# A change to a kernel

A Trainium2 kernel in Tile for eight cores. Each change is traced through the code before it is run; then its result is given, and at the end why.

## The inputs

From the reference program:

~~~python
kernel_name = 'mk_decoder_postln_d1_seqx_r4_506d6e'
~~~

The reference program's inputs, by name, type and shape, before any split over the cores:

~~~text
x: bfloat16 [32, 128, 256]
ctx_1024: bfloat16 [32, 128, 256]
L0_attn_W_xproj: bfloat16 [96, 256]
L0_attn_W_dt: bfloat16 [256, 64]
L0_attn_b_dt: bfloat16 [256]
L0_attn_A_log: bfloat16 [256, 16]
L0_xattn_Wq: bfloat16 [256, 256]
L0_xattn_Wk: bfloat16 [256, 256]
L0_xattn_Wv: bfloat16 [256, 256]
L0_xattn_Wo: bfloat16 [256, 256]
L0_xattn_ln_gamma: bfloat16 [256]
L0_xattn_ln_beta: bfloat16 [256]
L0_ffn_Wg: bfloat16 [256, 8]
L0_ffn_W1: bfloat16 [8, 256, 1024]
L0_ffn_b1: bfloat16 [8, 1024]
L0_ffn_W2: bfloat16 [8, 1024, 256]
L0_ffn_b2: bfloat16 [8, 256]
~~~

## The kernel

This version passes the check below. Parts that the changes do not touch are left out, as marked.

~~~python
import contextlib
import itertools
import concourse.bass as bass
import concourse.tile as tile
from concourse import mybir
BF = mybir.dt.bfloat16
F32 = mybir.dt.float32
ALU = mybir.AluOpType
ACT = mybir.ActivationFunctionType
AX = mybir.AxisListType
ALL = ("core_a", "core_b", "hbm")
GROUPS = [list(range(8))]
P = 128
NB = 4
D = 256
NS = 16
NH = 16
NE = 8
FF = 1024
KTOP = 1024
EPS = 1e-5
def input_shard_spec():
    return {
        "x": (ALL, None, None),
        "ctx_1024": (ALL, None, None),
    }
def kernel(tc: tile.TileContext, ins: dict, outs: list) -> None:
    nc = tc.nc
    with contextlib.ExitStack() as st:
        build(tc, nc, ins, outs[0], st)
def build(tc, nc, ins, out, st):
    ET = mybir.EngineType
    pid = nc.sync.partition_id()
    pid_v = nc.vector.partition_id()
    cp = st.enter_context(tc.sbuf_pool(name="const", bufs=1))
    wp = st.enter_context(tc.sbuf_pool(name="work", bufs=2))
    sp = st.enter_context(tc.sbuf_pool(name="small", bufs=4))
    dp = st.enter_context(tc.tile_pool(name="dram", bufs=1, space=bass.MemoryType.DRAM))
    ps = st.enter_context(tc.psum_pool(name="ps", bufs=2))
    man = contextlib.ExitStack()
    man.enter_context(tc.manual_schedule(engines={ET.PE, ET.Activation, ET.DVE, ET.Pool, ET.SP}))
    def psum_dbx():
        return ps.tile([P, 512], F32, name="dbx", tag="dbx", bufs=3)
    def psum_y():
        return ps.tile([P, 256], F32, name="yacc", tag="yacc", bufs=1)
    def psum_big():
        return ps.tile([P, 512], F32, name="big", tag="big", bufs=3)
    def psum_sm(shape, dt=F32):
        return ps.tile(shape, dt, name="sm", tag="sm", bufs=1)
    ones = cp.tile([P, P], BF, name="ones")
    nc.vector.memset(ones[:], 1.0)
    ident = cp.tile([P, P], BF, name="ident")
    nc.gpsimd.affine_select(
        out=ident[:], in_=ones[:], compare_op=ALU.is_equal, fill=0.0, base=0, pattern=[[-1, P]], channel_multiplier=1
    )
    def transpose(dst, src, n):
        nc.tensor.transpose(dst, src, ident[0:n, 0:n])
    warm = ps.tile([P, P], F32, name="warm", tag="yacc", bufs=1)
    for _ in range(28):
        nc.tensor.matmul(warm[:], ones[:], ones[:], start=True, stop=True)
    x_g = [cp.tile([P, 2, D], BF, name=f"x_sb{g}") for g in range(2)]
    x_sb = [x_g[b // 2][:, b % 2] for b in range(NB)]
    xr = ins["x"][:].rearrange("b t d -> t b d")
    wx_n = cp.tile([96, D], BF, name="wx_n")
    nc.scalar.dma_start(out=wx_n[:], in_=ins["L0_attn_W_xproj"][:])
    nc.sync.dma_start(out=x_g[0][:], in_=xr[:, 0:2])
    wdt_n = cp.tile([P, 2, 64], BF, name="wdt_n")
    nc.scalar.dma_start(out=wdt_n[:], in_=ins["L0_attn_W_dt"][:].rearrange("(k p) r -> p k r", p=P))
    alog = cp.tile([P, 2, NS], BF, name="alog")
    nc.sync.dma_start(out=alog[:], in_=ins["L0_attn_A_log"][:].rearrange("(k p) n -> p k n", p=P))
    vec_n = cp.tile([6, P], BF, name="vec_n")
# ... lines 72 to 75 left out
    c_sb = cp.tile([P, NB, D], BF, name="c_sb")
    nc.sync.dma_start(out=c_sb[:], in_=ins["ctx_1024"][:].rearrange("b t d -> t b d"))
    w_n = {}
    for nm in ("Wk", "Wv", "Wq", "Wo"):
        w_n[nm] = cp.tile([P, 2, D], BF, name="n_" + nm)
    def load_w(nm):
        nc.sync.dma_start(out=w_n[nm][:], in_=ins["L0_xattn_" + nm][:].rearrange("(k p) d -> p k d", p=P))
    negA = cp.tile([P, 2, NS], F32, name="negA")
    nc.scalar.activation(negA[:], alog[:], ACT.Exp)
    wxT = cp.tile([P, 2, 96], BF, name="wxT")
# ... lines 86 to 89 left out
    xT = cp.tile([P, 2, NB, P], BF, name="xT")
# ... lines 91 to 96 left out
    wdtT = cp.tile([64, 2, P], BF, name="wdtT")
# ... lines 98 to 103 left out
    vT = cp.tile([P, 6], F32, name="vT")
    nc.vector.tensor_copy(vT[:], vT_ps[:])
    xTf = xT[:].rearrange("p k b l -> p k (b l)")
    dtl = cp.tile([64, NB * P], BF, name="dtl")
    pl = psum_big()
# ... lines 109 to 112 left out
    delta_t = [cp.tile([P, NB, P], BF, name=f"delta{dt}") for dt in range(2)]
# ... lines 114 to 120 left out
    def act_e(*args, **kw):
        return nc.scalar.activation(*args, **kw).ins
# ... lines 123 to 126 left out
    b_tok = cp.tile([P, NB, NS], BF, name="b_tok")
# ... lines 128 to 131 left out
    cT = cp.tile([16, NB, P], BF, name="cT")
    nc.vector.tensor_copy(cT[:].rearrange("n b l -> n (b l)"), pc[0:16, :])
    u = [cp.tile([P, D], BF, name=f"u{b}") for b in range(NB)]
    c_dram = dp.tile([NB, NS, P], BF, name="c_dram")
    bdiag = [[None] * 4 for _ in range(NB)]
    def make_u(b):
        t = psum_sm([P, D], BF)
        for dt in range(2):
            transpose(t[:, dt * P : (dt + 1) * P], delta[b // 2][dt][:, b % 2, :], P)
        nc.vector.tensor_tensor(u[b][:], t[:], x_sb[b], ALU.mult)
    def make_bdiag(b, c, eng):
        bd = wp.tile([P, 4, P], BF, name="bdiag", tag="bdiag", bufs=8)
        bsrc = b_tok[:, b, c * 4 : c * 4 + 4].unsqueeze(2).to_broadcast([P, 4, P])
        if eng is nc.gpsimd:
            nc.gpsimd.affine_select(
                out=bd[:], in_=bsrc, compare_op=ALU.is_equal, fill=0.0, base=0, pattern=[[0, 4], [-1, P]], channel_multiplier=1
            )
        else:
            eng.tensor_tensor(bd[:], ident[:].unsqueeze(1).to_broadcast([P, 4, P]), bsrc, ALU.mult)
        bdiag[b][c] = bd
    a_t = {}
    def make_a_tile(g, dt, c):
        a = cp.tile([P, 2, 4, P], BF, name="a", tag=f"a{dt}{c}")
        nc.gpsimd.memset(a[:, :, :, 0:1], 0.0)
        a_t[g, dt, c] = a
    def exp_a(g, dt, n):
        act_e(
            a_t[g, dt, n // 4][:, :, n % 4, 1:P],
            delta[g][dt][:, :, 1:P],
            ACT.Exp,
            scale=negA[:, dt, n : n + 1],
        )
# ... lines 164 to 176 left out
    def load_cbc(b):
        cb = cp.tile([P, NS * P], BF, name="c_bc", tag="cbc", bufs=2)
        nc.sync.dma_start(
            out=cb[:], in_=c_dram[b].rearrange("n l -> (n l)").unsqueeze(0).to_broadcast([P, NS * P])
        )
        c_bc.append(cb)
# ... lines 183 to 189 left out
    wg = cp.tile([P, 2, NE], BF, name="wg")
    nc.sync.dma_start(out=wg[:], in_=ins["L0_ffn_Wg"][:].rearrange("(k p) e -> p k e", p=P))
    wgc = cp.tile([P, 2, 1], BF, name="wgc")
# ... lines 193 to 195 left out
    b1_n = cp.tile([64, P], BF, name="b1_n")
    nc.sync.dma_start(out=b1_n[:], in_=ins["L0_ffn_b1"][:].rearrange("e (f p) -> (e f) p", p=P))
    b2_sb = cp.tile([NE, D], BF, name="b2_sb")
# ... lines 199 to 201 left out
    for e in range(NE):
        t1 = cp.tile([P, 2, FF], BF, name=f"w1_{e}")
        nc.sync.dma_start(out=t1[:], in_=ins["L0_ffn_W1"][e].rearrange("(k p) f -> p k f", p=P))
        t2 = cp.tile([P, 8, D], BF, name=f"w2_{e}")
# ... lines 206 to 211 left out
    hm = cp.tile([P, 8], BF, name="hm")
# ... lines 213 to 218 left out
    qsc = cp.tile([P, 4], F32, name="qsc")
    nc.gpsimd.tensor_scalar(qsc[:], vT[:, 2:6], 0.25, None, ALU.mult)
    iota_p = cp.tile([P, 1], F32, name="iota_p")
    nc.gpsimd.iota(iota_p[:], pattern=[[0, 1]], base=0, channel_multiplier=1, allow_small_or_imprecise_dtypes=True)
    nhalf = cp.tile([P, 1], F32, name="nhalf")
    nc.gpsimd.memset(nhalf[:], -0.5)
    eps_t = cp.tile([P, 1], F32, name="eps_t")
    nc.gpsimd.memset(eps_t[:], EPS)
    last_exp = [None]
    def ln_stats(src, late=False):
        stt = sp.tile([P, 6], F32, name="bnst")
        nc.vector.bn_stats(stt[:], src)
        mv = sp.tile([P, 2], F32, name="bnmv")
        nc.vector.bn_aggr(mv[:], stt[:])
        rs = sp.tile([P, 2], F32, name="rstd")
        if late:
            nc.gpsimd.tensor_scalar(rs[:, 1:2], mv[:, 1:2], EPS, None, ALU.add)
            nc.gpsimd.tensor_tensor(rs[:, 0:1], rs[:, 1:2], nhalf[:], ALU.pow)
        else:
            act_e(rs[:, 1:2], mv[:, 1:2], ACT.Ln, bias=eps_t[:])
            last_exp[0] = act_e(rs[:, 0:1], rs[:, 1:2], ACT.Exp, scale=-0.5)
        return mv, rs
    def ln_nmr(mr):
        mv, rs = mr
        nm = sp.tile([P, 2], F32, name="nm")
        nc.scalar.activation(nm[:, 1:2], mv[:, 0:1], ACT.Copy, scale=-1.0)
        nc.scalar.activation(nm[:, 0:1], nm[:, 1:2], ACT.Copy, scale=rs[:, 0:1])
        return nm
    def ln_apply_act(dst, src, mr, nm):
        nc.scalar.activation(dst, src, ACT.Identity, scale=mr[1][:, 0:1], bias=nm[:, 0:1])
    def ln_apply(dst, src, mr):
        mv, rs = mr
        nc.vector.tensor_scalar(dst, src, mv[:, 0:1], rs[:, 0:1], ALU.subtract, ALU.mult)
    wT = {}
    def make_wT(nm):
        wT[nm] = cp.tile([P, 2, D], BF, name="T_" + nm)
        t = psum_big()[:].bitcast(BF).rearrange("p (k d) -> p k d", k=4)[:, 0:2]
        for ki in range(2):
            for ko in range(2):
                transpose(t[:, ki, ko * P : (ko + 1) * P], w_n[nm][:, ko, ki * P : (ki + 1) * P], P)
        nc.vector.tensor_copy(wT[nm][:], t)
    kmask = {}
    v_aug = {}
    def kv(b):
# ... lines 263 to 265 left out
        cTb = wp.tile([P, 2, P], BF, name="cTb")
        nc.scalar.copy(cTb[:], t[:])
        yield
        pk = psum_big()
        for k in range(2):
            nc.tensor.matmul(pk[:, 0:D], cTb[:, k], wT["Wk"][:, k], start=(k == 0), stop=(k == 1))
        for k in range(2):
            nc.tensor.matmul(pk[:, D : 2 * D], cTb[:, k], wT["Wv"][:, k], start=(k == 0), stop=(k == 1))
        yield
        mr = ln_stats(pk[:, 0:D], late=(b == 3))
        nm = ln_nmr(mr) if b == 2 else None
        va = cp.tile([P, NH, 17], BF, name=f"vaug{b}")
        nc.gpsimd.memset(va[:, :, 16:17], 1.0)
        vcopy = nc.vector.tensor_copy if b < 2 else nc.scalar.copy
        vcopy(va[:, :, 0:16], pk[:, D : 2 * D].rearrange("p (h d) -> p h d", h=NH))
        v_aug[b] = va
        yield
        kn = wp.tile([P, D], BF, name="kn")
        if b == 2:
            ln_apply_act(kn[:], pk[:, 0:D], mr, nm)
        else:
            ln_apply(kn[:], pk[:, 0:D], mr)
        t = psum_sm([P, 2, P], BF)
        for k in range(2):
            transpose(t[:, k], kn[:, k * P : (k + 1) * P], P)
        kT = wp.tile([P, 2, P], BF, name="kT", bufs=2)
        if b < 2:
            yield
        for k in range(2):
            if b < 2:
                nc.vector.tensor_scalar(
                    kT[:, k], t[:, k], vT[:, 2 + k : 3 + k], vT[:, 4 + k : 5 + k], ALU.mult, ALU.add
                )
            else:
                nc.scalar.activation(
                    kT[:, k], t[:, k], ACT.Identity, scale=vT[:, 2 + k : 3 + k], bias=vT[:, 4 + k : 5 + k]
                )
        if b >= 2:
            yield
        km = cp.tile([P, 2, 8, P], BF, name="kmask", bufs=2)
        kmask[b] = km
        def mask_part(k, q):
            nc.gpsimd.tensor_tensor(
                km[:, k, q * 4 : q * 4 + 4],
                kT[:, k].unsqueeze(1).to_broadcast([P, 4, P]),
                hm[:, q * 4 : q * 4 + 4].unsqueeze(2).to_broadcast([P, 4, P]),
                ALU.mult,
            )
        mask_part(0, 0)
# ... lines 315 to 320 left out
    for i in range(2):
        nm_t = cp.tile([P, P], BF, name=f"negm{i}")
        nc.gpsimd.memset(nm_t[:], 0.0)
        negm.append(nm_t)
    x2m12 = cp.tile([P, 2, D], BF, name="x2m12")
    x2m0 = cp.tile([P, D], BF, name="x2m0")
    x2m3 = cp.tile([P, D], BF, name="x2m3")
    x2m = [x2m0[:], x2m12[:, 0], x2m12[:, 1], x2m3[:]]
    xm = [cp.tile([P, 2, P], BF, name=f"xm{b}") for b in range(NB)]
    x2T = [cp.tile([P, 2, P], BF, name=f"x2T{b}") for b in range(NB)]
    pys = {}
    pd = {}
    def dbx(j):
        b, dt, ng = j // 8, (j % 8) // 4, j % 4
        pd[j] = psum_dbx()
        nc.tensor.matmul(
            pd[j][:],
            u[b][:, dt * P : (dt + 1) * P],
            bdiag[b][ng][:].rearrange("p n l -> p (n l)"),
            start=True,
            stop=True,
        )
    hcs = {}
    def ymm(b, q):
        dt, g2 = q // 2, q % 2
        if q == 0:
            pys[b] = psum_y()
            nc.tensor.matmul(pys[b][:], ident[:], x_sb[b], start=True, stop=True)
        for n in range(8):
            nc.tensor.matmul(
                pys[b][:, dt * P : (dt + 1) * P],
                hcs[b, q][:, n * P : (n + 1) * P],
                ident[:],
                start=False,
                stop=(g2 == 1 and n == 7),
                skip_group_check=True,
            )
    POOL_HC = {(b, q) for b in range(3) for q in (0, 1, 2)} | {(3, 0)}
    def stage1(b):
        for q in range(4):
            dt, g2 = q // 2, q % 2
            h = wp.tile([P, 8 * P], BF, name="h", bufs=2)
            for g in range(2):
                j = b * 8 + q * 2 + g
                nc.vector.tensor_tensor_scan(
# ... lines 366 to 368 left out
                    0.0,
                    ALU.mult,
                    ALU.add,
                )
                if 0 < j < 30:
                    dbx(j + 2)
                if g == 0:
                    hc = wp.tile([P, 8 * P], BF, name="hc", bufs=3)
# ... lines 377 to 380 left out
                if (b, q) in POOL_HC:
                    nc.gpsimd.tensor_tensor(
                        hc[:, sl], h[:, sl], c_bc[b][:, g2 * 1024 + g * 512 : g2 * 1024 + (g + 1) * 512], ALU.mult
                    )
                elif g == 1:
                    nc.vector.tensor_tensor(hc[:], h[:], c_bc[b][:, g2 * 1024 : (g2 + 1) * 1024], ALU.mult)
                yield
        ymm(b, 2)
        ymm(b, 3)
        yield
    def attention(b):
        x1 = wp.tile([P, D], BF, name="x1")
        mr = ln_stats(pys[b][:], late=(b >= 2))
        nm = ln_nmr(mr) if 3 > b >= 1 else None
        yield
        if 3 > b >= 1:
            ln_apply_act(x1[:], pys[b][:], mr, nm)
        else:
            ln_apply(x1[:], pys[b][:], mr)
        t = psum_sm([P, 2, P], BF)
        for k in range(2):
            transpose(t[:, k], x1[:, k * P : (k + 1) * P], P)
        x1T = wp.tile([P, 2, P], BF, name="x1T")
        nc.scalar.copy(x1T[:], t[:])
        pq = psum_big()[:, 0:D]
        for k in range(2):
            nc.tensor.matmul(pq, x1T[:, k], wT["Wq"][:, k], start=(k == 0), stop=(k == 1))
        yield
        mr = ln_stats(pq, late=(b >= 2))
        nm = ln_nmr(mr) if 3 > b >= 1 else None
        yield
        qn = wp.tile([P, D], BF, name="qn")
        if 3 > b >= 1:
            ln_apply_act(qn[:], pq, mr, nm)
        else:
            ln_apply(qn[:], pq, mr)
        t = psum_sm([P, 2, P], BF)
        for k in range(2):
            transpose(t[:, k], qn[:, k * P : (k + 1) * P], P)
        qT = wp.tile([P, 2, P], BF, name="qT")
        for k in range(2):
            nc.scalar.activation(
                qT[:, k], t[:, k], ACT.Identity, scale=qsc[:, k : k + 1], bias=qsc[:, 2 + k : 3 + k]
            )
        mx = sp.tile([P, NH], F32, name="mx")
        def smax(c):
            s_ps = psum_big()
            nc.tensor.matmul(
                s_ps[:],
                qT[:, c // 2],
                kmask[b][:, c // 2, (c % 2) * 4 : (c % 2) * 4 + 4, :].rearrange("p h k -> p (h k)"),
                start=True,
                stop=True,
            )
            return s_ps
        def smax2(c, s_ps):
            nc.vector.tensor_reduce(
                mx[:, c * 4 : (c + 1) * 4], s_ps[:].rearrange("p (h k) -> p h k", h=4), AX.X, ALU.max
            )
# ... lines 440 to 450 left out
        smax2(3, s3)
        ngm = negm[b % 2]
        nc.vector.tensor_scalar(ngm[:, 0:NH], mx[:], -1.0, None, ALU.mult)
        t = psum_sm([P, P], BF)
        transpose(t[:], ngm[:], P)
        mT = wp.tile([P, P], BF, name="mT")
        nc.scalar.copy(mT[:], t[:])
        ats_ = {}
        def st_exp(c):
            st_ps = psum_big()
            for hh in range(4):
                h = c * 4 + hh
                o = st_ps[:, hh * P : (hh + 1) * P]
                nc.tensor.matmul(o, kmask[b][:, c // 2, h % 8, :], qT[:, c // 2], start=True, stop=False)
                nc.tensor.matmul(o, ident[:, h : h + 1].to_broadcast([P, P]), mT[:], start=False, stop=True)
            at = wp.tile([P, 512], BF, name="at", bufs=2)
            act_e(at[:], st_ps[:], ACT.Exp)
            ats_[c] = at
# ... lines 469 to 471 left out
        yield
        pctx = psum_big()[:, 0 : NH * 17].rearrange("p (h d) -> p h d", h=NH)
        def ctx(c):
            for hh in range(4):
                h = c * 4 + hh
                nc.tensor.matmul(
                    pctx[:, h, :], ats_[c][:, hh * P : (hh + 1) * P], v_aug[b][:, h, :], start=True, stop=True
                )
# ... lines 480 to 487 left out
        rc = sp.tile([P, NH, 1], F32, name="rc")
        nc.vector.reciprocal(rc[:], pctx[:, :, 16:17])
        cn = wp.tile([P, NH, 16], BF, name="cn")
        nc.vector.tensor_tensor(cn[:], pctx[:, :, 0:16], rc[:].to_broadcast([P, NH, 16]), ALU.mult)
        t = psum_sm([P, 2, P], BF)
        cnf = cn[:].rearrange("p h d -> p (h d)")
        for k in range(2):
            transpose(t[:, k], cnf[:, k * P : (k + 1) * P], P)
        cnT = wp.tile([P, 2, P], BF, name="cnT")
        nc.scalar.copy(cnT[:], t[:])
        po = psum_big()[:, 0:D]
        nc.tensor.matmul(po, ident[:], x1[:], start=True, stop=False)
        for k in range(2):
            nc.tensor.matmul(po, cnT[:, k], wT["Wo"][:, k], start=False, stop=(k == 1))
        yield
        mr = ln_stats(po, late=(b >= 1))
        nm = ln_nmr(mr) if 3 > b >= 1 else None
        yield
        x2 = wp.tile([P, D], BF, name="x2")
        if 3 > b >= 1:
            ln_apply_act(x2[:], po, mr, nm)
        else:
            ln_apply(x2[:], po, mr)
        t = psum_sm([P, 2, P], BF)
        for k in range(2):
            transpose(t[:, k], x2[:, k * P : (k + 1) * P], P)
        nc.scalar.copy(x2T[b][:], t[:])
        gather_x2(b)
        yield
    wgr = cp.tile([P, 2, P], BF, name="wgr")
    rng = cp.tile([P, 1], F32, name="rng")
    b1T = cp.tile([P, 64], F32, name="b1T")
    phalf = cp.tile([P, 1], F32, name="phalf")
    nc.gpsimd.memset(phalf[:], 0.5)
    NR = 3
    steps = [cp.tile([P, 1], F32, name=f"step{r}") for r in range(NR)]
    lom = [cp.tile([P, 1], F32, name=f"lom{r}") for r in range(NR)]
    tpre = [cp.tile([P, 1], F32, name=f"tpre{r}") for r in range(NR)]
    tp = [cp.tile([P, 1], F32, name=f"tp{r}") for r in range(NR)]
    lo = [cp.tile([P, 1], F32, name=f"lo{r}") for r in range(NR + 1)]
    def setup():
        nc.gpsimd.tensor_copy(wgr[:], wgc[:].to_broadcast([P, 2, P]))
        yield
        pn = psum_sm([P, 65])
        for k in range(2):
            nc.tensor.matmul(pn[:, 0:1], wgr[:, k], wgc[:, k], start=(k == 0), stop=(k == 1))
        nc.scalar.activation(rng[:], pn[:, 0:1], ACT.Copy, bias=1e-20)
        nc.gpsimd.tensor_tensor(rng[:], rng[:], phalf[:], ALU.pow)
        for r in range(NR):
            nc.gpsimd.tensor_scalar(steps[r][:], rng[:], R2 / (128.0 ** (r + 1)), None, ALU.mult)
        nc.gpsimd.tensor_scalar(lo[0][:], rng[:], -R2 / 2, None, ALU.mult)
        nc.gpsimd.tensor_tensor(tp[0][:], iota_p[:], steps[0][:], ALU.mult)
        nc.gpsimd.tensor_tensor(tp[0][:], tp[0][:], lo[0][:], ALU.add)
        yield
        t = psum_sm([P, 64], BF)
        transpose(t[:], b1_n[:], 64)
        nc.scalar.copy(b1T[:], t[:])
        yield
    R2 = 32.0 * 1.02
    s_all = [cp.tile([P, 2, 512], F32, name=f"s_all{b}") for b in range(NB)]
    s_loc = [cp.tile([P, NE], F32, name=f"s_loc{b}") for b in range(NB)]
    ev = {}
    junk = cp.tile([P, 1024], mybir.dt.uint8, name="junk")
    junk2 = cp.tile([P, 1024], BF, name="junk2")
    cnt0 = cp.tile([P, 5], F32, name="cnt0")
    def gather_x2(b):
        ev[b] = wp.tile([P, 8, 2 * P], BF, name="ev", tag="ev", bufs=2)
        with tc.collective(replica_groups=GROUPS, shared_outs=[ev[b][:]], sems=1) as cc:
            inc = cc.remote_dma_broadcast_einops(
                ev[b][:],
                x2T[b][:].rearrange("p k t -> p (k t)"),
                remote_sem=cc.sems[0],
                repeat="R p f -> S p R f",
            )
            cc.wait_inc(cc.sems[0], inc, acquire=[ev[b][:]], expected_ns=3500)
    def logits(b, count=False):
        for half in range(2):
            pr = psum_big()
            for k in range(2):
                nc.tensor.matmul(
                    pr[:].rearrange("p (r t) -> p r t", r=4),
                    wgr[:, k],
                    ev[b][:, half * 4 : (half + 1) * 4, k * P : (k + 1) * P],
                    start=(k == 0),
                    stop=(k == 1),
                )
            nc.scalar.copy(s_all[b][:, half], pr[:])
            if count:
                nc.vector.tensor_scalar(
                    junk[:, 0:512], pr[:], tp[0][:, 0:1], 0.0, ALU.is_ge, ALU.add, accum_out=cnt0[:, 3 + half : 4 + half]
                )
    def mix(b):
        for k in range(2):
            nc.vector.tensor_copy(
                xm[b][:, k].rearrange("p (r t) -> p r t", r=8), ev[b][:, :, bass.ds(pid_v * 16 + k * P, 16)]
            )
        yield
        t = psum_sm([P, 2, P], BF)
        for k in range(2):
            transpose(t[:, k], xm[b][:, k], P)
        nc.scalar.copy(x2m[b], t[:].rearrange("p k t -> p (k t)"))
        pl = psum_sm([P, NE])
        for k in range(2):
            nc.tensor.matmul(pl[:], xm[b][:, k], wg[:, k], start=(k == 0), stop=(k == 1))
        yield
        nc.vector.tensor_copy(s_loc[b][:], pl[:])
        yield
    o_sb = {}
    def make_o(b):
        o = cp.tile([P, NE, D], BF, name=f"o{b}")
        o_sb[b] = [o[:, e] for e in range(NE)]
    ffn_psum = [psum_big]
    def psum_ffn():
        return ffn_psum[0]()
    def ffn_single(b):
        make_o(b)
        prev = None
        pend = []
        def flush():
            while pend:
                dst, po = pend.pop()
                nc.scalar.copy(dst, po[:, 0:D])
        def l1(e, hf, hid):
            ph = psum_ffn()
            for f4 in range(4):
                f = hf * 4 + f4
                for k in range(2):
                    nc.tensor.matmul(
                        ph[:, f4 * P : (f4 + 1) * P],
                        w1[e][:, k, f * P : (f + 1) * P],
                        xm[b][:, k],
                        start=(k == 0),
                        stop=(k == 1),
                    )
            for f4 in range(4):
                f = hf * 4 + f4
                nc.scalar.activation(
                    hid[:, f], ph[:, f4 * P : (f4 + 1) * P], ACT.Gelu, bias=b1T[:, e * 8 + f : e * 8 + f + 1]
                )
        def l2(e, hid):
            po = psum_ffn()
            for f in range(8):
                nc.tensor.matmul(po[:, 0:D], hid[:, f], w2[e][:, f], start=(f == 0), stop=(f == 7))
            pend.append((o_sb[b][e], po))
        for e in range(NE):
            hid = wp.tile([P, 8, P], BF, name="hid", bufs=2)
            l1(e, 0, hid)
            flush()
            yield
            l1(e, 1, hid)
            if prev is not None:
                l2(*prev)
            prev = (e, hid)
            yield
        flush()
        l2(*prev)
        yield
        flush()
        yield
    thr = cp.tile([P, NE, 1], F32, name="thr")
    def count(dst, b, r):
        nc.vector.tensor_scalar(
            junk[:],
            s_all[b][:].rearrange("p h t -> p (h t)"),
            tp[r][:, 0:1],
            0.0,
            ALU.is_ge,
            ALU.add,
            accum_out=dst,
        )
    def thr_pre(r):
        nc.vector.tensor_tensor(lom[r][:], lo[r][:], steps[r][:], ALU.subtract)
        if r + 1 < NR:
            nc.vector.scalar_tensor_tensor(tpre[r][:], iota_p[:], steps[r + 1][:, 0:1], lom[r][:], ALU.mult, ALU.add)
    def thr_counts(r):
        cd = cp.tile([P, 2], F32, name=f"cd{r}")
        sg = cp.tile([P, 2], F32, name=f"sg{r}")
        for i, b in enumerate((2, 3)):
            nc.scalar.activation(
                junk2[:],
                s_all[b][:].rearrange("p h t -> p (h t)"),
                ACT.Sign,
                scale=-1.0,
                bias=tp[r][:],
                accum_out=sg[:, i : i + 1],
            )
        for i in range(2):
            count(cd[:, i : i + 1], i, r)
        thr_pre(r)
        return cd, sg
    def thr_end(r, cnts):
        cs = cp.tile([P, 1], F32, name=f"cs{r}")
        ind = cp.tile([P, 1], BF, name=f"ind{r}")
        if r == 0:
            nc.vector.tensor_reduce(cs[:], cnt0[:], AX.X, ALU.add)
            nc.vector.tensor_scalar(ind[:], cs[:], float(KTOP) - 0.5, None, ALU.is_ge)
        else:
            cd, sg = cnts
            c2 = cp.tile([P, 2], F32, name=f"cc{r}")
            nc.vector.scalar_tensor_tensor(c2[:], sg[:], -0.5, cd[:], ALU.mult, ALU.add, accum_out=cs[:])
            nc.vector.tensor_scalar(ind[:], cs[:], float(KTOP) - 0.5 - 1024.0, None, ALU.is_ge)
        pj = psum_sm([P, 1])
        nc.tensor.matmul(pj[:], ones[:], ind[:], start=True, stop=True)
        if r + 1 < NR:
            nc.vector.scalar_tensor_tensor(
                tp[r + 1][:], pj[:], steps[r][:, 0:1], tpre[r][:], ALU.mult, ALU.add
            )
        nc.vector.scalar_tensor_tensor(lo[r + 1][:], pj[:], steps[r][:, 0:1], lom[r][:], ALU.mult, ALU.add)
    gm = cp.tile([P, NB, NE], F32, name="gm")
    gmb = cp.tile([P, NB, NE], BF, name="gmb")
    gt = cp.tile([P, NB, NE], F32, name="gt")
    msk = cp.tile([P, NB, NE], F32, name="msk")
    def thresholds():
        with tc.collective(replica_groups=GROUPS, shared_outs=[thr[:]], sems=1) as cc:
            inc = cc.remote_dma_broadcast_einops(
                thr[:], lo[NR][:], remote_sem=cc.sems[0], repeat="R p f -> S p R f"
            )
            cc.wait_inc(cc.sems[0], inc, acquire=[thr[:]], expected_ns=600)
    def gate_vals(b):
        nc.scalar.activation(gt[:, b], s_loc[b][:], ACT.Tanh, scale=0.5)
        nc.vector.tensor_scalar(gt[:, b], gt[:, b], 0.5, 0.5, ALU.mult, ALU.add)
    def gates():
        for b in (1, 2, 3, 0):
            nc.vector.tensor_tensor(msk[:, b], s_loc[b][:], thr[:].rearrange("p e o -> p (e o)"), ALU.is_ge)
        nc.vector.tensor_tensor(gm[:], gt[:], msk[:], ALU.mult)
        nc.vector.tensor_copy(gmb[:], gm[:])
    NSP = 3
    upper = cp.tile([P, P], BF, name="upper")
# ... lines 716 to 718 left out
    iota_s = cp.tile([P, P], BF, name="iota_s")
# ... lines 720 to 722 left out
    posm = cp.tile([P, NSP, NE], F32, name="posm")
    cnt_i = cp.tile([1, 1], mybir.dt.int32, name="cnt_i")
    def ranks():
        mskb = cp.tile([P, NB, NE], BF, name="mskb")
        nc.vector.tensor_copy(mskb[:], msk[:])
        pr = psum_sm([P, 4, NE])
        nc.tensor.matmul(pr[:, 0:3], upper[:], mskb[:, 1:4], start=True, stop=True)
        nc.tensor.matmul(
            pr[:, 1:3], ones[:], mskb[:, 1:2].to_broadcast([P, 2, NE]), start=False, stop=True, skip_group_check=True
        )
        nc.tensor.matmul(pr[:, 2:3], ones[:], mskb[:, 2:3], start=False, stop=True, skip_group_check=True)
        nc.vector.tensor_tensor(posm[:], pr[:, 0:3], msk[:, 1:4], ALU.mult)
        pc = psum_sm([P, NE])
        for b in range(1, 4):
            nc.tensor.matmul(pc[:], ones[:], mskb[:, b], start=(b == 1), stop=(b == 3))
        cm = cp.tile([P, 1], F32, name="cm")
# ... lines 739 to 741 left out
    def acc_start():
        a12 = psum_dbx()
        a3 = psum_y()
        accs.extend([a12[:, 0:D], a12[:, D : 2 * D], a3[:]])
        nc.tensor.matmul(a12[:], ident[:], x2m12[:].rearrange("p b d -> p (b d)"), start=True, stop=True)
        nc.tensor.matmul(a3[:], ident[:], x2m3[:], start=True, stop=True)
        for i in range(NSP):
            b = i + 1
            t = psum_sm([NE, P], BF)
            transpose(t[:], gmb[:, b], P)
            gmT = wp.tile([NE, P], BF, name="gmT")
            nc.vector.tensor_copy(gmT[:], t[:])
            nc.tensor.matmul(accs[i], gmT[:], b2_sb[:], start=False, stop=True, skip_group_check=True)
    def sparse_pass(r, hook=None):
        if r == 0:
            pos = posm
        else:
            pos = cp.tile([P, NSP, NE], F32, name=f"posm{r}")
            nc.vector.tensor_scalar(pos[:], posm[:], -128.0 * r, None, ALU.add)
        for e in range(NE):
            if hook is not None and e == 4:
                hook()
            pt = wp.tile([P, NSP, P], BF, name="pt", bufs=2)
            for i in range(NSP):
                nc.vector.tensor_scalar(pt[:, i], iota_s[:], pos[:, i, e : e + 1], None, ALU.is_equal)
            pg = psum_dbx()
            for k in range(2):
                for i in range(NSP):
                    nc.tensor.matmul(
                        pg[:, k * P : (k + 1) * P],
                        x2m[i + 1][:, k * P : (k + 1) * P],
                        pt[:, i],
                        start=(i == 0),
                        stop=(i == NSP - 1),
                    )
            for i in range(NSP):
                nc.tensor.matmul(
                    pg[:, 256:257], pt[:, i], gmb[:, i + 1, e : e + 1], start=(i == 0), stop=(i == NSP - 1)
                )
            xe = wp.tile([P, 2, P], BF, name="xe")
            nc.scalar.copy(xe[:].rearrange("p k t -> p (k t)"), pg[:, 0:256])
            gs = sp.tile([P, 1], F32, name="gs")
            nc.vector.tensor_copy(gs[:], pg[:, 256:257])
            tp = psum_sm([P, NSP, P], BF)
            for i in range(NSP):
                transpose(tp[:, i], pt[:, i], P)
            ptT = wp.tile([P, NSP, P], BF, name="ptT")
            nc.vector.tensor_copy(ptT[:], tp[:])
            hid = wp.tile([P, 8, P], BF, name="hid", bufs=2)
            for hf in range(2):
                ph = psum_big()
                for f4 in range(4):
                    f = hf * 4 + f4
                    for k in range(2):
                        nc.tensor.matmul(
                            ph[:, f4 * P : (f4 + 1) * P],
                            w1[e][:, k, f * P : (f + 1) * P],
                            xe[:, k],
# ... lines 800 to 802 left out
                for f4 in range(4):
                    f = hf * 4 + f4
                    nc.scalar.activation(
                        hid[:, f], ph[:, f4 * P : (f4 + 1) * P], ACT.Gelu, bias=b1T[:, e * 8 + f : e * 8 + f + 1]
                    )
            po = psum_big()
            for f in range(8):
                nc.tensor.matmul(po[:, 0:D], hid[:, f], w2[e][:, f], start=(f == 0), stop=(f == 7))
            oe = wp.tile([P, D], BF, name="oe")
            nc.vector.tensor_scalar(oe[:], po[:, 0:D], gs[:], None, ALU.mult)
            for i in range(NSP):
                nc.tensor.matmul(
                    accs[i],
# ... lines 816 to 821 left out
    def combine(b):
        t = psum_sm([NE, P], BF)
        transpose(t[:], gmb[:, b], P)
        gmT = wp.tile([NE, P], BF, name="gmT")
        nc.vector.tensor_copy(gmT[:], t[:])
        pr = psum_big()[:, 0:D]
        nc.tensor.matmul(pr, ident[:], x2m[b], start=True, stop=False)
        nc.tensor.matmul(pr, gmT[:], b2_sb[:], start=False, stop=False)
        for e in range(NE):
            dg = wp.tile([P, P], BF, name="dg", bufs=3)
            nc.vector.tensor_scalar(dg[:], ident[:], gm[:, b, e : e + 1], None, ALU.mult)
            nc.tensor.matmul(pr, dg[:], o_sb[b][e], start=False, stop=(e == NE - 1))
        finish(b, pr)
    outr = out[:].rearrange("(R b) (r t) d -> b R r (t d)", b=NB, t=16)
    def send(groups):
        fins = [dp.tile([8, P, D], BF, name=f"fin{b}") for b, _ in groups]
        with tc.collective(replica_groups=GROUPS, shared_outs=[f[:] for f in fins], sems=len(fins)) as cc:
            incs = []
            for i, (b, x3) in enumerate(groups):
                incs.append(
                    cc.remote_dma_broadcast_einops(
                        fins[i][:], x3[:], remote_sem=cc.sems[i], repeat="R p f -> S R p f"
                    )
                )
            for i, (b, x3) in enumerate(groups):
                cc.wait_inc(cc.sems[i], incs[i], acquire=[fins[i][:]], expected_ns=3500)
        for i, (b, x3) in enumerate(groups):
            nc.sync.dma_start(out=outr[b], in_=fins[i][:].rearrange("r (R t) d -> R r (t d)", t=16))
    def rstd_pool(dst, var):
        nc.gpsimd.tensor_scalar(dst, var, EPS, None, ALU.add)
        nc.gpsimd.tensor_tensor(dst, dst, nhalf[:].to_broadcast(list(dst.shape)), ALU.pow)
    def finish(b, src):
        mr = ln_stats(src, late=True)
        x3 = wp.tile([P, D], BF, name="x3")
        ln_apply(x3[:], src, mr)
        send([(b, x3)])
    def finish_sparse():
        mv = cp.tile([P, NSP, 2], F32, name="mv3")
        stt = cp.tile([P, NSP, 6], F32, name="bnst3")
        for i in range(NSP):
            nc.vector.bn_stats(stt[:, i], accs[i])
        for i in range(NSP):
            nc.vector.bn_aggr(mv[:, i], stt[:, i])
        rs = cp.tile([P, NSP, 1], F32, name="rs3")
        nc.gpsimd.tensor_scalar(rs[:], mv[:, :, 1:2], EPS, None, ALU.add)
        nc.gpsimd.tensor_tensor(rs[:], rs[:], nhalf[:].unsqueeze(1).to_broadcast([P, NSP, 1]), ALU.pow)
        groups = []
        for i in range(NSP):
            x3 = wp.tile([P, D], BF, name="x3s", bufs=3)
            nc.vector.tensor_scalar(x3[:], accs[i], mv[:, i, 0:1], rs[:, i], ALU.subtract, ALU.mult)
            groups.append((i + 1, x3))
        send(groups)
    def adv(g, n=1):
        for _ in range(n):
            if next(g, "end") == "end":
                return False
        return True
    def acts(lst):
        for f in lst:
            f()
            yield
    def exp_iter(g):
        for dt in range(2):
            for n in range(NS):
                if g == 0 and dt == 0 and n < 4:
                    continue
                if g == 1 and n % 4 == 0:
                    make_a_tile(1, dt, n // 4)
                exp_a(g, dt, n)
                yield
    ex0 = exp_iter(0)
    ex1 = exp_iter(1)
    kvg = [kv(b) for b in range(NB)]
    mx = [mix(b) for b in range(NB)]
    atg = [attention(b) for b in range(NB)]
    def bd(b, c):
        return lambda: make_bdiag(b, c, nc.gpsimd)
    def kvs(b):
        return lambda: adv(kvg[b])
    def wt(nm):
        return lambda: make_wT(nm)
    def mk_u(b):
        return lambda: make_u(b)
    side = {
        0: {
# ... lines 907 to 939 left out
    stp = setup()
    ffn0 = ffn_single(0)
    adv(ex0, 4)
    for j in range(3):
        dbx(j)
    for b in range(NB):
        s = stage1(b)
        for i in range(8):
            adv(s)
            if b == 3 and i == 7:
                adv(s)
            if b >= 2 and i < 5:
                adv(atg[b - 2])
            for f in side[b].get(i, ()):
                f()
            if b >= 1:
                adv(atg[b - 1])
            if b == 3 and i >= 3:
                adv(atg[2])
            if b == 2 and i in (1, 3, 5):
                adv(stp)
            if b == 3 and i < 3:
                adv(mx[0])
            if b == 3 and i == 5:
                logits(0)
                count(cnt0[:, 0:1], 0, 0)
            if b == 3:
                adv(ffn0, {1: 1, 2: 2, 3: 2, 4: 1}.get(i, 0))
            if b == 3 and i == 7:
                logits(1)
            if b == 0:
                adv(ex0, 4)
            elif b == 1 and i > 0:
                adv(ex1, 3)
            elif b == 2:
                adv(ex1, 3)
        if b < 3:
            adv(s)
    ffn_psum[0] = psum_dbx
    units = {0: 1, 2: 1, 4: 1, 8: 1, 10: 1}
    for i in range(12):
        adv(atg[3])
        if i in (1, 2, 3):
            adv(mx[1])
        if i == 5:
            count(cnt0[:, 1:2], 1, 0)
        if i == 8:
            logits(2)
        if i in (9, 10, 11):
            adv(mx[2])
        adv(ffn0, units.get(i, 0))
    count(cnt0[:, 2:3], 2, 0)
    thr_pre(0)
    adv(ffn0)
    for b in range(3):
        gate_vals(b)
    logits(3, count=True)
    adv(mx[3])
    thr_end(0, None)
    adv(mx[3])
    for r in (1, 2):
        c = thr_counts(r)
        adv(ffn0)
        adv(mx[3])
        thr_end(r, c)
    thresholds()
    gate_vals(3)
    while adv(ffn0):
        pass
    man.close()
# ... lines 1010 to 1013 left out
    combine(0)
    cnt_v = [None]
    def load_cnt():
        cnt_v[0] = nc.values_load(cnt_i[:], min_val=0, max_val=NSP * P)
    sparse_pass(0, load_cnt)
    with tc.If(cnt_v[0] > P):
        sparse_pass(1)
        sparse_pass(2)
    finish_sparse()
~~~

## The check

Each version is built for the chip and then run in the instruction-level simulator with its race detector on. The run must end, and the outputs must be finite and agree with the reference within bounds. A version can fail by a data race, a semaphore race, a deadlock, NaN or inf, wrong values, a read of memory that it has not written, or a refusal by the build. The simulator fills memory that was never written with NaN and refuses most reads of bytes that still belong to an earlier tile. Tile gives a tile its slot at its first write; tiles of one tag take their slots in the order in which the code first writes them, while other ready work may be reordered; a deadlock over slots is found when the kernel is built. The race detector takes semaphore waits and drains, with what follows from them, as order. Queue order serves between TensorE's matmuls and transposes, except in the row-tile case below; on another engine it does not order a compute instruction's write after an earlier compute instruction's read, whatever the distance. It also counts as data races, when nothing orders them, two engines on one PSUM bank and 32-partition quadrant, reads included; two matmuls from different row tiles of one tiling mode into one bank and quadrant; and two Pool instructions in which different Q7 cores both read or both write the same 16 partitions, the cores being counted from each operand's start partition. A wait on an engine's compute instruction covers its earlier compute instructions. Most reads of SBUF or PSUM bytes last written under another tensor's name are refused, padding included.

## Change 1, to the kernel above

~~~diff
--- before.py
+++ after.py
@@ -389,8 +389,9 @@
         ymm(b, 3)
         yield
     def attention(b):
+        cpy = nc.vector.tensor_copy if b == 3 else nc.scalar.copy
         x1 = wp.tile([P, D], BF, name="x1")
-        mr = ln_stats(pys[b][:], late=(b >= 2))
+        mr = ln_stats(pys[b][:], late=(b == 3))
         nm = ln_nmr(mr) if 3 > b >= 1 else None
         yield
         if 3 > b >= 1:
@@ -401,12 +402,12 @@
         for k in range(2):
             transpose(t[:, k], x1[:, k * P : (k + 1) * P], P)
         x1T = wp.tile([P, 2, P], BF, name="x1T")
-        nc.scalar.copy(x1T[:], t[:])
+        cpy(x1T[:], t[:])
         pq = psum_big()[:, 0:D]
         for k in range(2):
             nc.tensor.matmul(pq, x1T[:, k], wT["Wq"][:, k], start=(k == 0), stop=(k == 1))
         yield
-        mr = ln_stats(pq, late=(b >= 2))
+        mr = ln_stats(pq, late=(b == 3))
         nm = ln_nmr(mr) if 3 > b >= 1 else None
         yield
         qn = wp.tile([P, D], BF, name="qn")
@@ -419,9 +420,14 @@
             transpose(t[:, k], qn[:, k * P : (k + 1) * P], P)
         qT = wp.tile([P, 2, P], BF, name="qT")
         for k in range(2):
-            nc.scalar.activation(
-                qT[:, k], t[:, k], ACT.Identity, scale=qsc[:, k : k + 1], bias=qsc[:, 2 + k : 3 + k]
-            )
+            if b == 3:
+                nc.vector.tensor_scalar(
+                    qT[:, k], t[:, k], qsc[:, k : k + 1], qsc[:, 2 + k : 3 + k], ALU.mult, ALU.add
+                )
+            else:
+                nc.scalar.activation(
+                    qT[:, k], t[:, k], ACT.Identity, scale=qsc[:, k : k + 1], bias=qsc[:, 2 + k : 3 + k]
+                )
         mx = sp.tile([P, NH], F32, name="mx")
         def smax(c):
             s_ps = psum_big()
@@ -454,7 +460,7 @@
         t = psum_sm([P, P], BF)
         transpose(t[:], ngm[:], P)
         mT = wp.tile([P, P], BF, name="mT")
-        nc.scalar.copy(mT[:], t[:])
+        cpy(mT[:], t[:])
         ats_ = {}
         def st_exp(c):
             st_ps = psum_big()
@@ -494,13 +500,13 @@
         for k in range(2):
             transpose(t[:, k], cnf[:, k * P : (k + 1) * P], P)
         cnT = wp.tile([P, 2, P], BF, name="cnT")
-        nc.scalar.copy(cnT[:], t[:])
+        cpy(cnT[:], t[:])
         po = psum_big()[:, 0:D]
         nc.tensor.matmul(po, ident[:], x1[:], start=True, stop=False)
         for k in range(2):
             nc.tensor.matmul(po, cnT[:, k], wT["Wo"][:, k], start=False, stop=(k == 1))
         yield
-        mr = ln_stats(po, late=(b >= 1))
+        mr = ln_stats(po, late=(b == 3))
         nm = ln_nmr(mr) if 3 > b >= 1 else None
         yield
         x2 = wp.tile([P, D], BF, name="x2")
@@ -511,7 +517,7 @@
         t = psum_sm([P, 2, P], BF)
         for k in range(2):
             transpose(t[:, k], x2[:, k * P : (k + 1) * P], P)
-        nc.scalar.copy(x2T[b][:], t[:])
+        cpy(x2T[b][:], t[:])
         gather_x2(b)
         yield
     wgr = cp.tile([P, 2, P], BF, name="wgr")
@@ -544,7 +550,8 @@
         nc.scalar.copy(b1T[:], t[:])
         yield
     R2 = 32.0 * 1.02
-    s_all = [cp.tile([P, 2, 512], F32, name=f"s_all{b}") for b in range(NB)]
+    s01 = cp.tile([P, 2, 2, 512], F32, name="s01", tag="s01")
+    s_all = [s01[:, 0], s01[:, 1]] + [cp.tile([P, 2, 512], F32, name=f"s_all{b}")[:] for b in (2, 3)]
     s_loc = [cp.tile([P, NE], F32, name=f"s_loc{b}") for b in range(NB)]
     ev = {}
     junk = cp.tile([P, 1024], mybir.dt.uint8, name="junk")
@@ -596,9 +603,6 @@
     def make_o(b):
         o = cp.tile([P, NE, D], BF, name=f"o{b}")
         o_sb[b] = [o[:, e] for e in range(NE)]
-    ffn_psum = [psum_big]
-    def psum_ffn():
-        return ffn_psum[0]()
     def ffn_single(b):
         make_o(b)
         prev = None
@@ -608,7 +612,7 @@
                 dst, po = pend.pop()
                 nc.scalar.copy(dst, po[:, 0:D])
         def l1(e, hf, hid):
-            ph = psum_ffn()
+            ph = psum_dbx()
             for f4 in range(4):
                 f = hf * 4 + f4
                 for k in range(2):
@@ -624,31 +628,35 @@
                 nc.scalar.activation(
                     hid[:, f], ph[:, f4 * P : (f4 + 1) * P], ACT.Gelu, bias=b1T[:, e * 8 + f : e * 8 + f + 1]
                 )
-        def l2(e, hid):
-            po = psum_ffn()
-            for f in range(8):
+        def l2(e, hid, po, hf):
+            for f in range(hf * 4, hf * 4 + 4):
                 nc.tensor.matmul(po[:, 0:D], hid[:, f], w2[e][:, f], start=(f == 0), stop=(f == 7))
-            pend.append((o_sb[b][e], po))
-        for e in range(NE):
-            hid = wp.tile([P, 8, P], BF, name="hid", bufs=2)
-            l1(e, 0, hid)
-            flush()
-            yield
-            l1(e, 1, hid)
+            if hf == 1:
+                pend.append((o_sb[b][e], po))
+        for e in range(NE + 1):
+            if e < NE:
+                hid = wp.tile([P, 8, P], BF, name="hid", bufs=2)
+                l1(e, 0, hid)
+                flush()
+                yield
             if prev is not None:
-                l2(*prev)
+                po = psum_dbx()
+                l2(*prev, po, 0)
+                yield
+            if e < NE:
+                l1(e, 1, hid)
+                yield
+            if prev is not None:
+                l2(*prev, po, 1)
+                yield
             prev = (e, hid)
-            yield
-        flush()
-        l2(*prev)
-        yield
         flush()
         yield
     thr = cp.tile([P, NE, 1], F32, name="thr")
     def count(dst, b, r):
         nc.vector.tensor_scalar(
             junk[:],
-            s_all[b][:].rearrange("p h t -> p (h t)"),
+            s_all[b].rearrange("p h t -> p (h t)"),
             tp[r][:, 0:1],
             0.0,
             ALU.is_ge,
@@ -665,7 +673,7 @@
         for i, b in enumerate((2, 3)):
             nc.scalar.activation(
                 junk2[:],
-                s_all[b][:].rearrange("p h t -> p (h t)"),
+                s_all[b].rearrange("p h t -> p (h t)"),
                 ACT.Sign,
                 scale=-1.0,
                 bias=tp[r][:],
@@ -753,11 +761,9 @@
             nc.vector.tensor_copy(gmT[:], t[:])
             nc.tensor.matmul(accs[i], gmT[:], b2_sb[:], start=False, stop=True, skip_group_check=True)
     def sparse_pass(r, hook=None):
-        if r == 0:
-            pos = posm
-        else:
-            pos = cp.tile([P, NSP, NE], F32, name=f"posm{r}")
-            nc.vector.tensor_scalar(pos[:], posm[:], -128.0 * r, None, ALU.add)
+        pos = posm
+        if r > 0:
+            nc.vector.tensor_scalar(posm[:], posm[:], -128.0, None, ALU.add)
         for e in range(NE):
             if hook is not None and e == 4:
                 hook()
@@ -832,29 +838,43 @@
             nc.vector.tensor_scalar(dg[:], ident[:], gm[:, b, e : e + 1], None, ALU.mult)
             nc.tensor.matmul(pr, dg[:], o_sb[b][e], start=False, stop=(e == NE - 1))
         finish(b, pr)
-    outr = out[:].rearrange("(R b) (r t) d -> b R r (t d)", b=NB, t=16)
+    out1 = out[:].rearrange("(R b) (r t) d -> b R t r d", b=NB, t=16)
+    out2 = out[:].rearrange("(R b) (r t) d -> R t b r d", b=NB, t=16)
+    fin = {}
+    def make_fin(b):
+        if b < 2:
+            fin[b] = wp.tile([P, 8, D], BF, name=f"fin{b}", tag="ev", bufs=2)[:]
+        else:
+            f23 = cp.tile([P, 2, 8, D], BF, name="fin23", tag="s01")
+            fin[2], fin[3], fin["23"] = f23[:, 0], f23[:, 1], f23
     def send(groups):
-        fins = [dp.tile([8, P, D], BF, name=f"fin{b}") for b, _ in groups]
-        with tc.collective(replica_groups=GROUPS, shared_outs=[f[:] for f in fins], sems=len(fins)) as cc:
+        for b, _ in groups:
+            if b < 3:
+                make_fin(b)
+        with tc.collective(replica_groups=GROUPS, shared_outs=[fin[b] for b, _ in groups], sems=len(groups)) as cc:
             incs = []
             for i, (b, x3) in enumerate(groups):
                 incs.append(
-                    cc.remote_dma_broadcast_einops(
-                        fins[i][:], x3[:], remote_sem=cc.sems[i], repeat="R p f -> S R p f"
-                    )
+                    cc.remote_dma_broadcast_einops(fin[b], x3[:], remote_sem=cc.sems[i], repeat="R p f -> S p R f")
                 )
             for i, (b, x3) in enumerate(groups):
-                cc.wait_inc(cc.sems[i], incs[i], acquire=[fins[i][:]], expected_ns=3500)
-        for i, (b, x3) in enumerate(groups):
-            nc.sync.dma_start(out=outr[b], in_=fins[i][:].rearrange("r (R t) d -> R r (t d)", t=16))
-    def rstd_pool(dst, var):
-        nc.gpsimd.tensor_scalar(dst, var, EPS, None, ALU.add)
-        nc.gpsimd.tensor_tensor(dst, dst, nhalf[:].to_broadcast(list(dst.shape)), ALU.pow)
+                cc.wait_inc(cc.sems[i], incs[i], acquire=[fin[b]], expected_ns=3500)
+    def store(b):
+        for R in range(8):
+            eng = nc.sync if R % 2 == 0 else nc.scalar
+            if b < 2:
+                eng.dma_start(out=out1[b, R], in_=fin[b][R * 16 : (R + 1) * 16])
+            else:
+                eng.dma_start(
+                    out=out2[R, :, 2:4].rearrange("t b r d -> t (b r) d"),
+                    in_=fin["23"][R * 16 : (R + 1) * 16].rearrange("p b r d -> p (b r) d"),
+                )
     def finish(b, src):
         mr = ln_stats(src, late=True)
         x3 = wp.tile([P, D], BF, name="x3")
         ln_apply(x3[:], src, mr)
         send([(b, x3)])
+        store(b)
     def finish_sparse():
         mv = cp.tile([P, NSP, 2], F32, name="mv3")
         stt = cp.tile([P, NSP, 6], F32, name="bnst3")
@@ -871,6 +891,8 @@
             nc.vector.tensor_scalar(x3[:], accs[i], mv[:, i, 0:1], rs[:, i], ALU.subtract, ALU.mult)
             groups.append((i + 1, x3))
         send(groups)
+        store(1)
+        store(2)
     def adv(g, n=1):
         for _ in range(n):
             if next(g, "end") == "end":
@@ -963,8 +985,6 @@
             if b == 3 and i == 5:
                 logits(0)
                 count(cnt0[:, 0:1], 0, 0)
-            if b == 3:
-                adv(ffn0, {1: 1, 2: 2, 3: 2, 4: 1}.get(i, 0))
             if b == 3 and i == 7:
                 logits(1)
             if b == 0:
@@ -975,22 +995,23 @@
                 adv(ex1, 3)
         if b < 3:
             adv(s)
-    ffn_psum[0] = psum_dbx
-    units = {0: 1, 2: 1, 4: 1, 8: 1, 10: 1}
+    units = {0: 2, 1: 1, 2: 2, 3: 1, 4: 1, 8: 1, 9: 1, 10: 2}
     for i in range(12):
         adv(atg[3])
         if i in (1, 2, 3):
             adv(mx[1])
-        if i == 5:
+        adv(ffn0, units.get(i, 0))
+        if i == 4:
+            nc.scalar.preload_act_table_set("natural_log_exp_and_others")
+        if i == 7:
             count(cnt0[:, 1:2], 1, 0)
-        if i == 8:
+            nc.scalar.preload_act_table_set("gelu_and_others")
             logits(2)
-        if i in (9, 10, 11):
+        if i in (8, 9, 10):
             adv(mx[2])
-        adv(ffn0, units.get(i, 0))
     count(cnt0[:, 2:3], 2, 0)
     thr_pre(0)
-    adv(ffn0)
+    adv(ffn0, 3)
     for b in range(3):
         gate_vals(b)
     logits(3, count=True)
@@ -999,7 +1020,7 @@
     adv(mx[3])
     for r in (1, 2):
         c = thr_counts(r)
-        adv(ffn0)
+        adv(ffn0, 3)
         adv(mx[3])
         thr_end(r, c)
     thresholds()
@@ -1017,6 +1038,6 @@
         cnt_v[0] = nc.values_load(cnt_i[:], min_val=0, max_val=NSP * P)
     sparse_pass(0, load_cnt)
     with tc.If(cnt_v[0] > P):
-        sparse_pass(1)
-        sparse_pass(2)
+        with tc.For_i(0, 2, 1):
+            sparse_pass(1)
     finish_sparse()
~~~

### Trace

1. The hunks in order.
   - attention: `cpy` is DVE for b == 3 and ACT otherwise. `late` becomes b == 3 only. For b == 3 the `qT` scaling moves from ACT to DVE; x1T, mT, cnT and x2T move with `cpy`.
   - `s01` [P,2,2,512] F32, const tag "s01", holds s_all 0 and 1; s_all 2 and 3 become APs.
   - ffn_single: all PSUM from tag dbx, and l2 split into two halves.
   - count and thr_counts drop `[:]`. sparse_pass updates posm in place.
   - send and store: fin0 and fin1 in tag "ev", fin23 in tag "s01", stores on SP and ACT queues.
   - Driver: ffn0 leaves the b == 3 loop, new units, table preloads, mx[2] at i = 8, 9, 10, three ffn steps per threshold round, and `For_i(0, 2, 1)` inside the If.

2. Shared tag s01: s01 is 2·2·512·4 = 8192 B per partition, and fin23 is 2·8·256·2 = 8192 B. s01 is last read by `count(cd[:, i : i + 1], i, r)` at r = 2, and fin23 is first written by the collective in finish_sparse, later in the code. Nothing holds s01 beyond that. `s_all[b][:, half]` in logits slices an AP of [P,2,512], which fits.

3. Are fin0 and fin1 legal on tag "ev"? Each is 8·256·2 = 4096 B, the same as ev. With two slots, fin0 follows ev2, whose readers (logits(2), mix(2)) are emitted earlier; fin1 follows ev3 in the same way. Peers' writes go through `shared_outs`, as they do for ev.

4. Output indices: x3 row p is (batch core, t), and the source core is the token block. fin[p, r, d] sliced at R·16 gives [16 t, 8 r, 256]; `out1[b, R]` is [t, r, d]. For the pair, r steps 16·256 = 4096, eight of them make 32768, which is the b step, so (b r) merges. On the fin side b steps 2048 = 8·256. `make_fin(2)` also makes fin[3], and `if b < 3` avoids a second one. The addresses agree.

5. ffn_single slots (dbx has 3). In a middle trip, e = 3: l1(3,0) takes ph while po of e = 1 is pending, and flush copies that po out. Then po for e = 2 is taken, l1(3,1) takes ph, and the second half of l2 ends the group. At most one po and two ph are live. In the last trip, e = 8, no flush runs before po of e = 7. po of e = 6, the ph of l1(7,1) and po of e = 7 make three, and the final `while pend` copies both. hid has two buffers, and l2 of e−2 is finished in trip e−1. No block here. The yields are 2 + 7·4 + 2 + 1 = 33; the driver takes 11 + 9 and `while adv(ffn0)` takes the rest.

6. posm in place: loop trip 0 gives −128 and trip 1 gives −256, matching the old r = 1 and r = 2. Accumulators a12 and a3 live outside the loop; pg rotates over the other dbx slots. sparse_pass is partly left out, so its accs matmul arguments are not judged.

7. Next, operands of the moved work. `nc.vector.tensor_scalar(qT[:, k], t[:, k], qsc..., qsc...)` has one PSUM input and two F32 pointer scalars, legal for DVE. The `cpy` reads from PSUM into SBUF are legal too. That leaves the order on DVE: `manual_schedule` names PE, Activation, DVE, Pool and SP, so up to `man.close()` each engine's instructions are taken in the order the code issues them. The Trainium skill's PSUM page calls the VectorE queue strict FIFO, so a waiting DVE instruction holds the ones behind it.

8. Does some tile of tag "sm" (bufs=1) wait on a DVE read that now stands behind a DVE instruction needing that tile? mix leaves one open over a yield: step two does `pl = psum_sm([P, NE])` and its matmuls, then yields; step three does `nc.vector.tensor_copy(s_loc[b][:], pl[:])`. So pl keeps the only sm slot until that DVE copy.

9. Run the final loop. atg[3] starts here, since its first step reads pys[3].
   - i = 0: atg[3] step one, ln_stats of pys[3].
   - i = 1: step two, x1, t, x1T and pq; then mx[1] step one, the xm copies.
   - i = 2: step three, ln_stats of pq; then mx[1] step two, t, x2m, pl, with pl left open.
   - i = 3: step four: qn by `ln_apply` on DVE, `t = psum_sm([P, 2, P], BF)`, two transposes, and the two qT instructions. Only afterwards comes mx[1] step three, the s_loc[1] copy of pl.
   All yields up to step four of attention are printed, so this alignment does not rest on the lines left out.

10. Follow i = 3. The transposes of qn need the sm slot, which pl of mix(1) holds until `tensor_copy(s_loc[1], pl)`. In the changed version DVE order is: qn apply, qT k = 0, qT k = 1, then (after any later attention DVE work of this step) the s_loc[1] copy. qT k = 0 reads t, which the transposes have not written. So PE waits for the slot, the slot for the s_loc copy, the copy for qT in front of it, and qT for PE. The circle is closed.

11. Was it open before? There, qT was `nc.scalar.activation`, so ACT waited on t while DVE passed from the qn apply to the s_loc copy, freed pl and let PE go on. Moving qT to DVE for b == 3 is what closes the circle. A second buffer would break the circle, but `bufs=1` stands in psum_sm, and with dbx 3, yacc 1 and big 3 the pool already takes all eight PSUM banks, so another tag would have to give one up.

12. The same pattern for mx[2] at i = 9 and 10 depends on which attention step falls at i = 10. The yields in attention's omitted lines decide that, so no finding there. mx[0] runs beside attention 1 and 2, whose copies stay on ACT.

13. `preload_act_table_set` is a builder call about which the Trainium skill does not say; it touches no tile. side's entries are partly left out; the printed driver gives mx[1] exactly its three steps at i = 1, 2, 3.

14. Weighing: data layout, tags, ffn slots and the loop hold on the printed lines. The sm slot cycle at i = 3 is certain if DVE keeps code order under manual_schedule, and it is met while the kernel is being built. The forecast is a deadlock over the sm slot; the remaining doubt is whether the scheduler may lift the s_loc copy ahead of qT.

Verdict before the run: it deadlocks (chance of passing: 17 in 100).

### Result

The version deadlocked.

~~~text
concourse.bass_interp.DeadlockException: Deadlock detected!
Tile sm_1532 (needed by I-1533, InstMatmult from kernel.py::57) is waiting for a slot of tag 'sm' (without tag= or offset=, a tile's tag is its name) of pool 'ps' (bufs=1); all of that tag's slots are held by sm_1509.
If the tiles on a line above must be live at the same time, raise bufs= for their tag or give some of them another tag.
Core 0, ins I-1534, InstMatmult from kernel.py::57 deadlocked waiting for instruction I-1533, InstMatmult from kernel.py::57 to start in instruction I-1534
Core 0, ins I-1536, InstTensorScalarPtr from kernel.py::424 deadlocked waiting for instruction I-1533, InstMatmult from kernel.py::57 to complete in instruction I-1536
Core 0, ins I-1536, InstTensorScalarPtr from kernel.py::424 deadlocked waiting for instruction I-1534, InstMatmult from kernel.py::57 to complete in instruction I-1536
Core 0, ins I-1537, InstTensorScalarPtr from kernel.py::424 deadlocked waiting for instruction I-1536, InstTensorScalarPtr from kernel.py::424 to start in instruction I-1537
Core 0, ins I-1540, InstMatmult from kernel.py::434 deadlocked waiting for instruction I-1536, InstTensorScalarPtr from kernel.py::424 to complete in instruction I-1540
Core 0, ins I-1540, InstMatmult from kernel.py::434 deadlocked waiting for instruction I-1534, InstMatmult from kernel.py::57 to start in instruction I-1540
Core 0, ins I-1542, InstMatmult from kernel.py::434 deadlocked waiting for instruction I-1536, InstTensorScalarPtr from kernel.py::424 to complete in instruction I-1542
Core 0, ins I-1542, InstMatmult from kernel.py::434 deadlocked waiting for instruction I-1540, InstMatmult from kernel.py::434 to start in instruction I-1542
Core 0, ins I-1543, InstTensorCopy from kernel.py::600 deadlock
~~~

## Trying a fix

Step 10 found this: sm_1532 is the qn transpose tile, sm_1509 is pl of mix(1), and I-1536 and I-1537 at line 424 are the qT instructions. The InstTensorCopy line is cut. mix(1) must close pl before i = 3; shifting its steps keeps qT on DVE.

~~~diff
--- before.py
+++ after.py
@@ -999,5 +999,5 @@
     for i in range(12):
         adv(atg[3])
-        if i in (1, 2, 3):
+        if i in (0, 1, 2):
             adv(mx[1])
         adv(ffn0, units.get(i, 0))
~~~

At i = 1 mix(1) opens pl after x1T is issued; at i = 2 attention only takes statistics, then the s_loc[1] copy frees pl, ahead of qn and qT on DVE. ev[1] is gathered well before, likely at b = 3, i = 4. The remaining risk is mix(2), open from i = 9 to 10: with twelve attention steps, i = 10 is statistics too, but that count rests on left-out yields. Chance of passing: 80 in 100.

The patched version passed the check.

The run confirms that the cycle is gone, and that neither `mix(2)` nor anything behind it blocks. The twelve attention steps in the forecast were a guess at left-out yields; the pass fits them without counting them. The patch cures the fault for the check; the patched version was not run on a chip. It gives up the later place of the `xm[1]` copies. Reading `pl` before mix's second `yield` should open the cycle too, by the same order.

## Why change 1 failed

With one slot in tag `sm`, the read that frees a tile must not stand, on its engine, behind an instruction whose input needs that slot. The order is the code's: `manual_schedule` names DVE, and each `psum_sm` tile takes the single slot. Before the change the `s_loc` copy of `mix(1)` stood after the same yield, but `qT` ran on ACT, so DVE went on to the copy.

On a chip. The build stops while the instructions are being ordered, so no program exists and nothing reaches a chip.

The trace in hindsight. Step 10 decided it, on the alignment worked out in step 9. The result settles the doubt in step 14: the `s_loc` copy was not lifted ahead of `qT`. Recounted: ffn yields 2 + 28 + 2 + 1 = 33, loop units 11, later advances 9, `s01` and `fin23` 8192 B each, fin0 4096 B. Step 12 left `mx[2]` open because of left-out yields; the patched version still holds its `pl` from i = 9 to i = 10 and passes, so no cycle closes there. Step 11's second buffer is not run.

To carry over. When an instruction moves to another engine under `manual_schedule`, check whether its input needs, directly or through other instructions, a slot of a tag whose slots are all held, and whether the read that would free one now stands behind the moved instruction on that engine. A tile held across a generator's `yield` is an easy place to miss this.
